# A change to a kernel

A Trainium2 kernel in raw Bass. Each change is traced through the code before it is run; then its result is given, and at the end why.

## The inputs

The reference program's inputs, by name, type and shape:

~~~text
L0_attn_x: float32 [8, 256, 128]
L0_attn_wq: float32 [128, 128]
L0_attn_wk: float32 [128, 128]
L0_attn_wv: float32 [128, 128]
L0_attn_wgq: float32 [128, 64]
L0_attn_wgk: float32 [128, 64]
L0_attn_wgv: float32 [128, 64]
L0_attn_r_out_w: float32 [64, 128]
L0_attn_gate_local_w: float32 [16, 8]
L0_attn_gate_remote_w: float32 [16, 8]
L0_attn_w_out: float32 [128, 128]
L0_ffn_Wg: float32 [128, 8]
L0_ffn_bg: float32 [8]
L0_ffn_W1: float32 [8, 128, 512]
L0_ffn_b1: float32 [8, 512]
L0_ffn_W2: float32 [8, 512, 128]
L0_ffn_b2: float32 [8, 128]
L0_c: float32 [8, 128]
L0_wmod: float32 [128, 768]
L1_attn_Wq: float32 [128, 128]
L1_attn_Wk: float32 [128, 128]
L1_attn_Wv: float32 [128, 128]
L1_attn_Wo: float32 [128, 128]
L1_ffn_w_gate: float32 [352, 128]
L1_ffn_w_up: float32 [352, 128]
L1_ffn_w_down: float32 [128, 352]
L1_c: float32 [8, 128]
L1_wmod: float32 [128, 768]
~~~

## The kernel

This version passes the check below. Parts that the changes do not touch are left out, as marked.

~~~python
from contextlib import ExitStack
import concourse.bass as bass
from concourse import mybir
ALU = mybir.AluOpType
ACT = mybir.ActivationFunctionType
BF16 = mybir.dt.bfloat16
F32 = mybir.dt.float32
I32 = mybir.dt.int32
F32R = mybir.dt.float32r
AX = mybir.AxisListType.X
P = 128
C = 128
B = 8
T = 2
H = 16
HD = 8
# ... lines 17 to 23 left out
PAD = 64
# ... lines 25 to 36 left out
def wait(eng, sem, value):
    if isinstance(value, int) and value <= 0:
        return
    eng.wait_ge(sem, value)
def settle(eng):
    eng.nop(nofuse=True)
class Chain:
    def __init__(self, eng, sem, start=0):
        self.eng, self.sem, self.n, self.it, self.per = eng, sem, start, None, 0
    def __call__(self, ins):
        ins.then_inc(self.sem, 1)
        self.n += 1
        self.eng.wait_ge(self.sem, self.n if self.it is None else self.it * self.per + self.n)
    def enter(self, it, first, per):
        self.it, self.per, self.at = it, per, self.n
        self.n -= first * per
    def leave(self, first, trips):
        took = self.n + first * self.per - self.at
        assert took == self.per, (self.sem, took, self.per)
        self.n = self.at + trips * self.per
# ... lines 57 to 67 left out
        for par in range(2):
# ... lines 69 to 75 left out
def first_stats(nc, dve, m, i):
    stats, mv = m["first_stats"], m["first_mv"]
    for t in range(T):
        last = nc.vector.bn_stats(stats[:, t, :], m["x"][:, t, :])
    last.then_inc(m["s_first_stats"], 1)
    dve.wait_ge(m["s_first_stats"], i + 1)
    settle(dve)
    for t in range(T):
        last = nc.vector.bn_aggr(mv[:, t, :], stats[:, t, :])
    last.then_inc(m["s_first_mv"], 1)
def first_rstd(nc, pool, m, i):
    mv, veps, rstd, shift = (m["first_" + n] for n in ("mv", "veps", "rstd", "shift"))
    pool.wait_ge(m["s_first_mv"], i + 1)
    settle(pool)
# ... lines 90 to 95 left out
def first_norm(nc, act, m, i):
    act.wait_ge(m["s_first_rstd"], i + 1)
    for t in range(T):
        nc.scalar.activation(m["first_xn"][:, t, :], m["x"][:, t, :], ACT.Identity, bias=m["first_shift"][:, t:t + 1],
                             scale=m["first_rstd"][:, t:t + 1])
def setup(nc, io, m, loads):
    with ExitStack() as ctx:
        def sb(name, shape, dt=F32):
            return ctx.enter_context(nc.sbuf_tensor(name, shape, dt))
        def sem(name):
            return ctx.enter_context(nc.semaphore(name))
# ... lines 107 to 119 left out
        s_con, s_c, s_wm, s_wq, s_w0, s_exp, s_pe, s_dve, s_chain, s_pool = [
            sem(n) for n in ["ld_const", "ld_c", "ld_wmod", "ld_wq0", "ld_w0", "c_exp_done", "pe_filled", "dve_done",
# ... lines 122 to 124 left out
        block = ctx.enter_context(nc.Block())
        @block.sync
        def _(sp):
# ... lines 128 to 135 left out
            for i, n in enumerate(["Wq", "Wk", "Wv", "Wo"]):
# ... lines 137 to 140 left out
        @block.scalar
        def _(act):
# ... lines 143 to 146 left out
            nc.scalar.activation(c_exp[:], c_sb[:], ACT.Exp, scale=-1.0).then_inc(s_exp, 1)
            act.dma_start(m["wgq"][:], io["L0_attn_wgq"]).then_inc(s_w0, 16)
# ... lines 149 to 155 left out
            act.dma_start(m["bg"][:], io["L0_ffn_bg"].rearrange("(a e) -> a e", a=1).to_broadcast([P, E])).then_inc(loads["ffn"], 16)
# ... lines 157 to 160 left out
        @block.gpsimd
        def _(pool):
            link = Chain(pool, s_pool)
            nc.gpsimd.memset(m["hT"][:], 0.0)
# ... lines 165 to 174 left out
        @block.vector
        def _(dve):
# ... lines 177 to 211 left out
            nc.vector.tensor_copy(m["WG"][:], ps[4][:, 0:32]).then_inc(s_dve, 1)
            dve.wait_ge(s_dve, 5)
        @block.tensor
# ... lines 215 to 232 left out
            last.then_inc(s_pe, 1)
            pe.wait_ge(s_dve, 3)
            nc.tensor.matmul(ps[4][:, 0:32], wqT0[:], G[:].rearrange("p a h -> p (a h)"), start=True, stop=True).then_inc(s_pe, 1)
def attention(nc, m, layer):
    L0 = layer == 0
    W = 32 if L0 else 64
    J = P // W
    KW = 2 * W
    FR = P // J
    NP = C // FR
# ... lines 243 to 249 stand in the diff
    GATE = (0, 2) if L0 else (6, 1)
    with ExitStack() as ctx:
        def sb(name, shape, dt=F32):
            return ctx.enter_context(nc.sbuf_tensor(f"a{layer}_{name}", shape, dt))
        def pb(name):
            return ctx.enter_context(nc.psum_tensor(f"a{layer}_{name}", [P, 512], F32))
        def sem(name):
            return ctx.enter_context(nc.semaphore(f"a{layer}_{name}"))
        stats = sb("stats", [P, T, 6])
        mv = sb("mv", [P, T, 2])
# ... lines 260 to 263 left out
        xn = sb("xn", [P, T, C])
        Km = [sb(f"Km{k}", [P, NP * T, 4, KW]) for k in range(2)]
        prob = sb("prob", [P, 4, 512])
        nmax = sb("nmax", [P, 2, 8])
        pT = sb("pT", [P, 2, 512])
        Osel = sb("Osel", [P, T, H, 9])
        coef = sb("coef", [P, 2, T, H])
        comb = sb("comb", [P, T, C])
        combT = sb("combT", [P, T, P])
        yg = sb("yg", [P, T, C])
# ... lines 274 to 280 stand in the diff
            recl = sb("recl", [P, LATH])
            rem = sb("rem", [P, T, 64])
            remT = sb("remT", [64, T, P])
            local = sb("local", [P, T, C])
            remote = sb("remote", [P, T, C])
        Qbd = [sb(f"Qbd{k}", [P, 4, T, P]) for k in range(2)]
        V_sb = [sb(f"V{k}", [P, 8 * 8 * 18 if L0 else 4 * H * 9]) for k in range(2)]
        V = [v[:].rearrange("p (w a e) -> p w a e", w=8, e=18) if L0 else v[:].rearrange("p (w h e) -> p w h e", w=4, e=9)
             for v in V_sb]
        hT, GV, con, identb, modT, x = (m[k] for k in ["hT", "GV", "con", "identb", "modT", "x"])
        wk, wv = (m["wk0"][:], m["wv0"][:]) if L0 else (m["w1T"][:, 0, :], m["w1T"][:, 1, :])
        wo = m["wo0"][:] if L0 else m["w1T"][:, 2, :]
        WqD = m["WqD0" if L0 else "WqD1"]
        gates_b = m["gates0"] if L0 else m["rows1"]
        ident = con[:, K_ID:K_ID + 128]
        bankS = [pb("S0"), pb("S1")]
        bankT = [pb("T0"), pb("T1")]
        bankO = [pb("O0"), pb("O1")]
        bankJ = [pb("J0"), pb("J1")]
        bank_of = {name: bankJ[i % 2] for i, name in enumerate(NAMES)}
        filled = {name: sem(f"{name}_filled") for name in NAMES}
        read = {name: sem(f"{name}_read") for name in NAMES}
# ... lines 303 to 311 stand in the diff
        block = ctx.enter_context(nc.Block())
        if L0:
            @block.sync
            def _(sp):
                sp.wait_ge(loads["mod"], 16)
                rows = m["mod_dram"].rearrange("b l (a j c) -> b l a j c", a=2, j=3)
                for a in range(2):
                    sp.dma_start(m["gates0"][:, :, C * a:C * a + C], rows[:, 0, a, 2, :].unsqueeze(0).to_broadcast([P, B, C]))\
                        .then_inc(loads["rows"], 16)
                sp.dma_start(m["rows1"][:], m["mod_dram"][:, 1, 2 * C:6 * C].unsqueeze(0).to_broadcast([P, B, 4 * C]))\
# ... lines 322 to 327 stand in the diff
        def kind(u):
            return u % NT == 1, (u % NT) // 2
        @block.gpsimd
        def _(pool):
            link = Chain(pool, s_pch)
            link.per_pair = 2 * (2 + L0)
            def rstd_of(b):
                pool.wait_ge(s_mv, b)
                wait(pool, s_xn, b - 1)
                settle(pool)
                nc.gpsimd.tensor_scalar_mul(negmean[:], mv[:, :, 0], -1.0)
# ... lines 339 to 355 stand in the diff
                p2 = pair[:].rearrange("p (n c) -> p n c", c=2)
                for i in range(2):
                    last = nc.gpsimd.tensor_tensor(pool4[:, i, :], p2[:, :, 0], p2[:, :, 1], ALU.add)
                last.then_inc(s_pool4, 1)
            def slot(b, k, par):
# ... lines 361 to 367 stand in the diff
                    wait(pool, s_comb, b - 1)
                    nc.gpsimd.tensor_tensor(local[:].rearrange("p t (h d) -> p (t h) d", d=HD),
                                            Osel[:, :, :, 0:8].rearrange("p t h d -> p (t h) d"),
                                            coef[:, 0].rearrange("p t h -> p (t h)").unsqueeze(2).to_broadcast([P, T * H, HD]),
                                            ALU.mult).then_inc(s_loc, 1)
                    pool.wait_ge(s_loc, b)
                    pool.wait_ge(read["R"], b)
                    wait(pool, filled["CT"], b - 1)
                    nc.gpsimd.tensor_tensor(comb[:], local[:], remote[:], ALU.add).then_inc(s_comb, 1)
                if k == GATE[0] and has(b - GATE[1], 0, B):
                    gb = b - GATE[1]
                    pool.wait_ge(read["Y"], gb + 1)
                    xt = x[:, bass.ds(T * gb, T), :]
                    nc.gpsimd.tensor_tensor(xt, xt, yg[:], ALU.add).then_inc(s_x, 1)
                if isinstance(b, int) and b == B and k == 2:
                    first_rstd(nc, pool, m, 2 * layer + 1)
            def prologue():
                for k in range(2):
                    last = nc.gpsimd.memset(V_sb[k][:], 0.0 if L0 else 1.0)
                if L0:
                    link(last)
                    for r in range(2):
                        for k in range(2):
                            last = nc.gpsimd.memset(V[k][64 * r:64 * r + 64, :, :, 9 * r + 8:9 * r + 9], 1.0)
# ... lines 392 to 396 left out
        @block.vector
        def _(dve):
            link = Chain(dve, s_dch)
            link.per_pair = 2 * (NU + 1 + (NT if L0 else 1))
            def stats_of(b):
                wait(dve, s_rstd, b - 1)
# ... lines 403 to 405 left out
                settle(dve)
                for t in range(T):
                    last = nc.vector.bn_aggr(mv[:, t, :], stats[:, t, :])
                last.then_inc(s_mv, 1)
            def spread_q(b, par, name):
                bank = bank_of[name]
                dve.wait_ge(filled[name], b + 1)
                for v in range(2 if L0 else 4):
                    var = 2 * int(name[1]) + v
                    src = bank[:, 256 * v:256 * v + 256] if L0 else bank[:, 256 * (v // 2):256 * (v // 2) + 256]
                    mask = con[:, K_Q0:K_Q0 + 128] if L0 else con[:, K_Q1 + 128 * (v % 2):K_Q1 + 128 * (v % 2) + 128]
                    last = nc.vector.tensor_tensor(Qbd[par][:, var, :, :], src.rearrange("p (t q) -> p t q", t=T),
                                                   mask.unsqueeze(1).to_broadcast([P, T, P]), ALU.mult)
                last.then_inc(read[name], 1)
            def latents(b, par):
                bank = bank_of["GB"]
                dve.wait_ge(filled["GB"], b + 1)
                nc.vector.tensor_tensor(GKm[par][:], bank[0:64, 0:NLAT].unsqueeze(1).to_broadcast([64, LATH, NLAT]),
                                        con[0:64, K_GK:K_GK + LATH].unsqueeze(2).to_broadcast([64, LATH, NLAT]), ALU.mult)
                for r in range(2):
                    last = nc.vector.tensor_scalar(
                        GV[par][64 * r:64 * r + 64, :, 9 * r:9 * r + 8],
                        bank[64 * r:64 * r + 64, 64:128].rearrange("p (a r d) -> p a r d", r=2, d=HD)[:, :, r, :],
                        0.25, None, ALU.mult)
                last.then_inc(read["GB"], 1)
            def softmax_shift(n, u, slot_of):
# ... lines 432 to 437 left out
                nc.vector.tensor_tensor(prob[:, slot_of, :].rearrange("p (h k) -> p h k", h=heads), s3,
                                        mx.unsqueeze(2).to_broadcast([P, heads, 512 // heads]), ALU.subtract).then_inc(s_shift, 1)
            def read_o(n, b, u):
                t = u // NT
                if not L0:
                    if u % NT != NT - 1:
                        return
                    dve.wait_ge(s_pv, n + 1)
                    for j in range(J):
                        o = bankO[t][W * j:W * j + W, 0:H * 18].rearrange("p (h j e) -> p h j e", j=J, e=9)[:, :, j, :]
                        last = nc.vector.tensor_copy(Osel[W * j:W * j + W, t, :, :], o)
# ... lines 449 to 452 left out
                if lat:
                    o = bankO[u % 2][:, 0:72].rearrange("p (h e) -> p h e", e=9)
                    link(nc.vector.reciprocal(recl[:], o[:, :, 8]))
                    wait(dve, filled["RT"], b)
                    nc.vector.tensor_tensor(rem[:, t, :].rearrange("p (h d) -> p h d", d=HD), o[:, :, 0:8],
                                            recl[:].unsqueeze(2).to_broadcast([P, LATH, HD]), ALU.mult).then_inc(s_oev, 1)
                    return
                wait(dve, s_loc, b)
                for j in range(J):
                    o = bankO[u % 2][W * j:W * j + W, 0:288].rearrange("p (a j e) -> p a j e", j=J, e=18)[:, :, j, :]
                    dst = Osel[W * j:W * j + W, t, 8 * g:8 * g + 8, :].rearrange("p (a r) e -> p a (r e)", r=2)
                    last = nc.vector.tensor_copy(dst, o)
                last.then_inc(s_oev, 1)
            def combine(b, par):
                dve.wait_ge(s_oev, NOE * (b + 1))
                if not L0:
                    link(nc.vector.reciprocal(coef[:, 0], Osel[:, :, :, 8]))
                    nc.vector.tensor_tensor(comb[:].rearrange("p t (h d) -> p (t h) d", d=HD),
                                            Osel[:, :, :, 0:8].rearrange("p t h d -> p (t h) d"),
# ... lines 472 to 478 stand in the diff
                nc.vector.reciprocal(coef[:], coef[:]).then_inc(s_coef, 1)
            def scale_remote(b):
                dve.wait_ge(s_coef, b + 1)
                dve.wait_ge(filled["R"], b + 1)
                wait(dve, s_comb, b)
                nc.vector.tensor_tensor(remote[:].rearrange("p t (h d) -> p t h d", d=HD),
                                        bank_of["R"][:, 0:256].rearrange("p (t h d) -> p t h d", t=T, d=HD),
                                        coef[:, 1].unsqueeze(3).to_broadcast([P, T, H, HD]), ALU.mult).then_inc(read["R"], 1)
            def gate_y(b):
                dve.wait_ge(filled["Y"], b + 1)
                wait(dve, s_x, b)
                nc.vector.tensor_tensor(yg[:], bank_of["Y"][:, 0:256].rearrange("p (t c) -> p t c", t=T),
                                        gates_b[:, b, 0:C].unsqueeze(1).to_broadcast([P, T, C]), ALU.mult).then_inc(read["Y"], 1)
            def slot(b, k, par):
                if L0 and k == 0 and isinstance(b, int) and b == 1:
                    dve.wait_ge(loads["rows"], 16 * 3)
                if k == GATE[0] and has(b - GATE[1], 0, B):
                    gate_y(b - GATE[1])
                n, ub, u, _ = near(b, k, 0)
                if has(ub, 0, B):
                    softmax_shift(n, u, (NU * par + u) % 4)
                if L0 and k == 3 and has(b - 1, 0, B):
                    scale_remote(b - 1)
                n3, ub3, u3, _ = near(b, k, 3)
                for name, jb in jobs(b, k if L0 else k - 1):
                    if name in ("Q0", "Q1"):
# ... lines 505 to 510 stand in the diff
                    combine(b - 1, 1 - par)
                if k == (3 if L0 else 5) and has(b, 0, B - 2):
                    stats_of(b + 2)
                if L0 and isinstance(b, int) and b == -1 and k == 4:
                    dve.wait_ge(s_turned, 1)
                    for j in range(2):
                        nc.vector.tensor_copy(m["WqD1"][:, :, j, :], bankT[0][:, 0:128].rearrange("p (g f) -> p g f", g=2))
                    nc.vector.tensor_copy(m["w1T"][:], bankT[0][:, 128:512].rearrange("p (w f) -> p w f", w=3))
                    nc.vector.tensor_copy(m["b1T"][:], bankT[1][:, 0:E * HC]).then_inc(s_taken, 1)
                if isinstance(b, int) and b == B and k == 1:
                    dve.wait_ge(s_x, 1)
# ... lines 522 to 525 left out
        @block.scalar
        def _(act):
            def normalise(b):
                act.wait_ge(s_rstd, b)
                wait(act, filled["T"], b)
                for t in range(T):
                    last = nc.scalar.activation(xn[:, t, :], x[:, T * b + t, :], ACT.Identity, bias=shift[:, t:t + 1],
                                                scale=rstd[:, t:t + 1])
                last.then_inc(s_xn, 1)
            def evacuate(b, par, name):
                bank = bank_of[name]
                act.wait_ge(filled[name], b + 1)
                if name == "T":
                    if L0:
                        wait(act, s_pool4, b)
                    last = nc.scalar.activation(hT[:, PAD:PAD + T * P], bank[:, 0:T * P], ACT.Identity,
                                                bias=modT[:, layer, 0, bass.ds(b, 1)], scale=modT[:, layer, 1, bass.ds(b, 1)])
                elif name == "K":
                    for s in range(4):
# ... lines 545 to 562 stand in the diff
                elif name == "CT":
                    last = nc.scalar.copy(combT[:], bank[:, 0:256].rearrange("p (t q) -> p t q", t=T))
                last.then_inc(read[name], 1)
            def slot(b, k, par):
                if k == 0 and has(b + 1, 1, B):
                    normalise(b + 1)
                if isinstance(b, int) and b == B and k == 4:
                    first_norm(nc, act, m, 2 * layer + 1)
                n1, ub1, u1, _ = near(b, k, 1)
                if has(ub1, 0, B):
                    act.wait_ge(s_tr, n1 + 1)
                    wait(act, s_pv, n1 - 1)
                    nc.scalar.copy(pT[:, u1 % 2, :], bankT[u1 % 2][:]).then_inc(s_pT, 1)
                if has(b, 0, B):
# ... lines 577 to 579 left out
                    nc.scalar.activation(prob[:, r, :], prob[:, r, :], ACT.Exp).then_inc(s_prob, 1)
                for at, name, db in JOBS:
                    if at == k and has(b + db, 0, B) and name not in ("Q0", "Q1", "GB", "R", "Y"):
# ... lines 583 to 586 left out
        @block.tensor
        def _(pe):
            def bank_free(b, i):
                if not isinstance(b, int):
                    q = (i - 2) % len(JOBS)
                    _, name, db = JOBS[q]
                    pe.wait_ge(read[name], b + db + (1 if q < i else 0))
                    return
                for q in range(i % 2, len(JOBS), 2):
                    _, name, db = JOBS[q]
                    if q != i:
                        wait(pe, read[name], max(0, min(B, b + db + (1 if q < i else 0))))
            def job(b, name):
                bank = bank_of[name]
                if name == "T":
                    first = isinstance(b, int) and b == 0
                    if not first:
                        pe.wait_ge(s_xn, b)
                    for t in range(T):
                        last = nc.tensor.transpose(bank[:, P * t:P * t + P], (m["first_xn"] if first else xn)[:, t, :], ident)
                elif name == "K":
                    pe.wait_ge(read["T"], b + 1)
                    for p in range(NP):
                        for j in range(J):
                            at = PAD + W * (j - 1)
                            rhs = hT[:, at:at + T * P].rearrange("p (t q) -> p t q", t=T)[:, :, 0:KW]
                            last = nc.tensor.matmul(bank[FR * j:FR * j + FR, T * KW * p:T * KW * (p + 1)],
                                                    wk[:, FR * p:FR * p + FR], rhs, start=True, stop=True)
                elif name[0] == "Q":
                    for v in range(2):
                        p = 2 * int(name[1]) + v
# ... lines 618 to 639 stand in the diff
                    settle(pe)
                    for t in range(T):
                        last = nc.tensor.transpose(bank[0:64, P * t:P * t + P], rem[:, t, :], ident)
                elif name == "R":
                    pe.wait_ge(read["RT"], b + 1)
                    for t in range(T):
                        last = nc.tensor.matmul(bank[:, C * t:C * t + C], remT[:, t, :], m["rout"][:], start=True, stop=True)
                elif name == "CT":
                    pe.wait_ge(s_comb, b + 1)
                    for t in range(T):
                        last = nc.tensor.transpose(bank[:, P * t:P * t + P], comb[:, t, :], ident)
                else:
                    pe.wait_ge(read["CT"], b + 1)
                    for t in range(T):
                        last = nc.tensor.matmul(bank[:, C * t:C * t + C], combT[:, t, :], wo, start=True, stop=True)
                last.then_inc(filled[name], 1)
            def scores(n, b, u, par):
                t = u // NT
                lat, g = kind(u) if L0 else (False, u % NT)
                if u == 0:
                    for name in ("K", "Q0", "Q1") if L0 else ("K", "Q0"):
                        pe.wait_ge(read[name], b + 1)
                if lat and t == 0:
                    pe.wait_ge(read["GA"], b + 1)
                    pe.wait_ge(read["GB"], b + 1)
                wait(pe, s_shift, n - 1)
                bank = bankS[u % 2]
                if lat:
                    mask = m["maskb"][:, 128 + 64 * t:192 + 64 * t].unsqueeze(1).to_broadcast([P, LATH, NLAT])
                elif L0:
                    mask = m["maskb"][:, 64 * t:64 * t + 64].unsqueeze(1).to_broadcast([P, 4, KW])
                else:
                    mask = m["maskb"][:, 256 + 128 * t:384 + 128 * t].unsqueeze(1).to_broadcast([P, 4, KW])
                if not L0 or lat:
                    nc.tensor.matmul(bank[:], identb[:], mask, start=True, stop=False)
                if lat:
                    last = nc.tensor.matmul(bank[:], GQT[par][:, t, :], GKm[par][:].rearrange("p h n -> p (h n)"), start=False, stop=True)
                elif L0:
                    for i in range(2):
                        p = 2 * g + i
                        nc.tensor.matmul(bank[:, 256 * i:256 * i + 256], identb[:], mask, start=True, stop=False)
                        last = nc.tensor.matmul(bank[:, 256 * i:256 * i + 256], Qbd[par][:, p, t, :],
                                                Km[par][:, T * p + t, :, :].rearrange("p s k -> p (s k)"), start=False, stop=True)
                else:
                    last = nc.tensor.matmul(bank[:], Qbd[par][:, g, t, :],
                                            Km[par][:, T * (g // 2) + t, :, :].rearrange("p s k -> p (s k)"), start=False, stop=True)
                last.then_inc(s_scores, 1)
            def turn(n, u, r):
                pe.wait_ge(s_prob, n + 1)
                wait(pe, s_pT, n - 1)
                for i in range(4):
                    last = nc.tensor.transpose(bankT[u % 2][:, P * i:P * i + P], prob[:, r, P * i:P * i + P], ident)
                last.then_inc(s_tr, 1)
            def values(n, b, u, par):
                t = u // NT
                lat, g = kind(u) if L0 else (False, u % NT)
# ... lines 696 to 703 stand in the diff
                    wait(pe, s_oev, T * b + t - 1)
                for i in range(4):
                    lhsT = pT[:, u % 2, P * i:P * i + P]
                    if lat:
                        out, rhs = bankO[u % 2][:, 18 * i:18 * i + 18], GV[par][:, i, :]
                    elif L0:
                        out, rhs = bankO[u % 2][:, 72 * i:72 * i + 72], V[par][:, 4 * t:4 * t + 4, 4 * g + i, :]
                    else:
                        h = 4 * g + i
                        out, rhs = bankO[t][:, 18 * h:18 * h + 18], V[par][:, 2 * t:2 * t + 2, h, :]
                    last = nc.tensor.matmul(out, lhsT, rhs, start=True, stop=True)
                last.then_inc(s_pv, 1)
            def slot(b, k, par):
                todo = [(i, name, b + db) for i, (at, name, db) in enumerate(JOBS) if at == k]
# ... lines 718 to 731 left out
                for step in range(2):
                    for i, name, jb in todo[step:step + 1]:
                        if has(jb, 0, B):
                            bank_free(b, i)
                            job(jb, name)
# ... lines 737 to 739 left out
def build(nc, io, out):
    with ExitStack() as ctx:
        def sb(name, shape, dt=F32):
            return ctx.enter_context(nc.sbuf_tensor(name, shape, dt))
        m = {
# ... lines 745 to 748 left out
            "wgq": sb("wgq", [P, 64]), "wgk": sb("wgk", [P, 64]), "wgv": sb("wgv", [P, 64]), "rout": sb("rout", [64, C]),
            "WG": sb("WG", [P, 32]), "WqD0": sb("WqD0", [P, 4, 4, 32]), "WqD1": sb("WqD1", [P, 2, 2, 64]),
# ... lines 751 to 753 left out
            "hT": sb("hT", [P, PAD + T * P + PAD]), "mhalf": sb("mhalf", [P, 2]),
# ... lines 755 to 772 left out
def experts(nc, io, m, loads):
    with ExitStack() as ctx:
        def sb(name, shape, dt=F32):
            return ctx.enter_context(nc.sbuf_tensor(f"e_{name}", shape, dt))
        def pb(name):
            return ctx.enter_context(nc.psum_tensor(f"e_{name}", [P, 512], F32))
        def sem(name):
            return ctx.enter_context(nc.semaphore(f"e_{name}"))
        stats, mv, veps, rstd = sb("stats", [P, T, 6]), sb("mv", [P, T, 2]), sb("veps", [P, T]), sb("rstd", [P, T])
        xn = sb("xn", [P, T, C])
        hTe = [sb(f"hT{k}", [P, T * P]) for k in range(2)]
        hTs = [[sb(f"hT{k}{part}", [P, T * P], F32R) for part in "hl"] for k in range(2)]
# ... lines 785 to 798 left out
        s_hid, s_gelu, s_y, s_acc, s_ff, s_fe, s_mv, s_rstd, s_xn, s_lg, s_ex, s_sel, s_x, s_dch, s_pch = [sem(n) for n in [
            "hidden_ready", "gelu_done", "y_ready", "accumulated", "front_filled", "front_read", "stats_ready", "rstd_ready",
            "xn_ready", "logits_ready", "exp_ready", "weights_ready", "x_updated", "dve_chain", "pool_chain"]]
        s_hTs, s_w1h, s_w1s = [sem(n) for n in ["features_split", "w1_high", "w1_split"]]
        NF = 4
        fronts = [(1, "T"), (2, "G"), (5, "ST"), (6, "B2")]
        job = {name: i for i, (_, name) in enumerate(fronts)}
        block = ctx.enter_context(nc.Block())
        @block.sync
        def _(sp):
            for i, n in enumerate(["w_gate", "w_up"]):
# ... lines 810 to 812 left out
        @block.gpsimd
        def _(pool):
            link = Chain(pool, s_pch)
            link.per_pair = 4
            def rstd_of(b):
                pool.wait_ge(s_mv, b)
                settle(pool)
                link(nc.gpsimd.tensor_scalar_add(veps[:], mv[:, :, 1], 1e-5))
                nc.gpsimd.tensor_tensor(rstd[:], veps[:], m["mhalf"][:, 0:T], ALU.pow).then_inc(s_rstd, 1)
            def update(b, par):
                pool.wait_ge(s_acc, E * (b + 1))
                wait(pool, s_x, b)
                link(nc.gpsimd.tensor_tensor(yg[:], acc[par][:], m["gates0"][:, b, C:2 * C].unsqueeze(1).to_broadcast([P, T, C]),
                                             ALU.mult))
                xt = x[:, bass.ds(T * b, T), :]
                nc.gpsimd.tensor_tensor(xt, xt, yg[:], ALU.add).then_inc(s_x, 1)
# ... lines 829 to 839 left out
        @block.vector
        def _(dve):
# ... lines 842 to 844 left out
            def stats_of(b):
                wait(dve, s_xn, b - 1)
# ... lines 847 to 849 left out
                settle(dve)
                for t in range(T):
                    last = nc.vector.bn_aggr(mv[:, t, :], stats[:, t, :])
                last.then_inc(s_mv, 1)
            def normalise(b):
                dve.wait_ge(s_rstd, b)
# ... lines 856 to 859 left out
                last.then_inc(s_xn, 1)
            def logits(b):
                dve.wait_ge(s_ff, NF * b + job["G"] + 1)
                wait(dve, s_ex, b)
                link(nc.vector.tensor_tensor(lg[:], bankF[:, 0:T * E].rearrange("p (t e) -> p t e", t=T),
                                             m["bg"][:].unsqueeze(1).to_broadcast([P, T, E]), ALU.add))
                link(nc.vector.tensor_reduce(top[:], lg[:], AX, ALU.max))
                nc.vector.tensor_tensor(lg[:], lg[:], top[:].unsqueeze(2).to_broadcast([P, T, E]), ALU.subtract).then_inc(s_fe, 1)
            def select(b, par):
# ... lines 869 to 871 left out
                link(nc.vector.tensor_tensor(prb[:], ex[:], tot[:].unsqueeze(2).to_broadcast([P, T, E]), ALU.mult))
                other = prb[:].unsqueeze(2).to_broadcast([P, T, E, E])
                own = prb[:].unsqueeze(3).to_broadcast([P, T, E, E])
# ... lines 875 to 878 left out
                link(nc.vector.tensor_tensor(eq2, eq2, con[:, K_TRI:K_TRI + E * E].unsqueeze(1).to_broadcast(flat), ALU.mult))
# ... lines 880 to 885 left out
                nc.vector.tensor_tensor(sel[par][:], prb[:], tot[:].unsqueeze(2).to_broadcast([P, T, E]), ALU.mult).then_inc(s_sel, 1)
            def accumulate(n, b, e, par):
                dve.wait_ge(s_y, n + 1)
                if e == 0:
                    dve.wait_ge(s_fe, NF * (b + 1))
                    wait(dve, s_x, b - 1)
# ... lines 892 to 905 left out
            def slot(b, k, par):
# ... lines 907 to 929 left out
                if isinstance(b, int) and b == B - 1 and k == 2:
                    dve.wait_ge(s_x, 1)
# ... lines 932 to 941 left out
        @block.scalar
        def _(act):
            def feed_h(b, par):
                act.wait_ge(s_ff, NF * b + 1)
                nc.scalar.activation(hTe[par][:], bankF[:, 0:T * P], ACT.Identity,
                                     bias=modT[:, 0, 3, bass.ds(b, 1)], scale=modT[:, 0, 4, bass.ds(b, 1)]).then_inc(s_fe, 1)
# ... lines 948 to 953 left out
            def high_weights(e):
                nc.scalar.copy(w1s[0][:, e], m["w1"][:, e]).then_inc(s_w1h, 1)
            def fronts_of(b, k, par):
                if k == 1:
                    feed_h(b, par)
                if k == 3:
                    act.wait_ge(s_fe, NF * b + job["G"] + 1)
                    wait(act, s_sel, b)
                    nc.scalar.activation(ex[:], lg[:], ACT.Exp).then_inc(s_ex, 1)
                if k == 5:
                    act.wait_ge(s_ff, NF * b + job["ST"] + 1)
                    nc.scalar.copy(selT[:], bankF[0:E, 0:T * P]).then_inc(s_fe, 1)
                if k == 6:
                    act.wait_ge(s_ff, NF * b + job["B2"] + 1)
                    wait(act, s_acc, E * (b - 1) + 1)
                    nc.scalar.copy(b2s[:], bankF[:, 0:T * C].rearrange("p (t c) -> p t c", t=T)).then_inc(s_fe, 1)
# ... lines 970 to 991 left out
        @block.tensor
        def _(pe):
            def front(b, par, name):
                i = job[name]
                wait(pe, s_fe, NF * b + i)
                if name == "T":
                    first = isinstance(b, int) and b == 0
                    if not first:
                        pe.wait_ge(s_xn, b)
                    for t in range(T):
                        last = nc.tensor.transpose(bankF[:, P * t:P * t + P], (m["first_xn"] if first else xn)[:, t, :], ident)
                elif name == "G":
# ... lines 1004 to 1006 left out
                elif name == "ST":
                    pe.wait_ge(s_sel, b + 1)
                    settle(pe)
# ... lines 1010 to 1015 left out
            def hidden(n, e, par):
                for c in range(HC):
                    wait(pe, s_gelu, HC * (n - 1) + c + 1)
                    for i, (pw, px) in enumerate(PRODUCTS):
# ... lines 1020 to 1030 left out
            def slot(b, k, par):
# ... lines 1032 to 1043 left out
                if has(b, 0, B - 1):
                    for at, name in fronts:
                        if at == k:
# ... lines 1047 to 1058 left out
class Chain2:
    def __init__(self, eng, sem, per_pair):
        self.eng, self.sem, self.n, self.it, self.per, self.per_pair = eng, sem, 0, None, 0, per_pair
    def mark(self, ins):
        ins.then_inc(self.sem, 1)
        self.n += 1
    def meet(self):
        self.eng.wait_ge(self.sem, self.n if self.it is None else self.it * self.per + self.n)
    enter, leave = Chain.enter, Chain.leave
class Quantiser:
    STEPS = 7
    def __init__(self, nc, ctx, name, n):
        def sb(s, shape):
            return ctx.enter_context(nc.sbuf_tensor(f"{name}_{s}", shape, F32))
# ... lines 1073 to 1077 left out
    def step(self, k, i, chain, src3):
# ... lines 1079 to 1085 left out
        elif k == 1:
            chain.mark(v.tensor_scalar(self.sc[:], self.sc[:], 1.0 / 6.0, 1e-12, ALU.mult, ALU.max))
        elif k == 2:
            chain.mark(v.reciprocal(self.rs[:], self.sc[:]))
        elif k == 3:
            v.scalar_tensor_tensor(self.v[:].rearrange("p (g k) -> p g k", k=16), src3, TIE,
                                   self.rs[:].unsqueeze(2).to_broadcast(blocks), ALU.mult, ALU.mult).then_inc(self.scaled, 1)
        elif k == 4:
            chain.eng.wait_ge(self.scaled, i + 1)
            chain.mark(v.tensor_scalar(self.mag[:].bitcast(I32), self.v[:].bitcast(I32), EXPONENT, None, ALU.bitwise_and))
        elif k == 5:
            chain.mark(v.tensor_scalar(self.mag[:], self.mag[:], 1.0, ROUND, ALU.max, ALU.mult))
        elif k == 6:
# ... lines 1099 to 1101 left out
    def rescale(self, eng, v, i, out):
        eng.wait_ge(self.rounded, i + 1)
        v.tensor_tensor(out.rearrange("p (g k) -> p g k", k=16), self.grid[:].rearrange("p (g k) -> p g k", k=16),
                        self.sc[:].unsqueeze(2).to_broadcast([P, self.n // 16, 16]), ALU.mult).then_inc(self.done, 1)
def quant_ffn(nc, m, loads, out):
    with ExitStack() as ctx:
        def sb(name, shape, dt=F32):
            return ctx.enter_context(nc.sbuf_tensor(f"q_{name}", shape, dt))
        def sem(name):
            return ctx.enter_context(nc.semaphore(f"q_{name}"))
# ... lines 1112 to 1129 left out
        (s_wT, s_wTe, s_xT, s_xTe, s_gu, s_sg, s_u, s_uT, s_uTe, s_y, s_yg, s_x, s_mv, s_rstd, s_xn, s_h, s_out, s_dch,
         s_pch) = [sem(n) for n in ["w_transposed", "w_ready", "x_transposed", "xT_ready", "gate_up_ready", "silu_ready", "u_ready",
                                    "u_transposed", "uT_ready", "y_ready", "yg_ready", "x_updated", "stats_ready", "rstd_ready",
                                    "xn_ready", "h_ready", "stored", "dve_chain", "pool_chain"]]
        block = ctx.enter_context(nc.Block())
        @block.sync
        def _(sp):
            for b in range(B):
                sp.wait_ge(s_x, b + 2)
                sp.dma_start(out[b].rearrange("(t p) f -> p t f", p=P), x[:, T * b:T * b + T, :]).then_inc(s_out, 16)
            sp.wait_ge(s_out, 16 * B)
        @block.gpsimd
        def _(pool):
            link = Chain(pool, s_pch)
            link.per_pair = 2 * 3
            def rstd_of(b):
                pool.wait_ge(s_mv, b)
                wait(pool, s_xn, b - 1)
                settle(pool)
# ... lines 1149 to 1151 left out
                nc.gpsimd.tensor_tensor(shift[:], rstd[:], negmean[:], ALU.mult).then_inc(s_rstd, 1)
            def modulate(b):
                first = isinstance(b, int) and b == 0
                if not first:
                    pool.wait_ge(s_xn, b)
                link(nc.gpsimd.tensor_tensor(xm[:], (m["first_xn"] if first else xn)[:], rows[:, b, 2 * C:3 * C].unsqueeze(1).to_broadcast([P, T, C]), ALU.mult))
                wait(pool, qx.scaled, b)
                nc.gpsimd.tensor_tensor(h[:], xm[:], rows[:, b, C:2 * C].unsqueeze(1).to_broadcast([P, T, C]), ALU.add)\
# ... lines 1160 to 1163 left out
            def slot(after, k, par):
# ... lines 1165 to 1173 left out
                if has(b, 1, B + 1):
                    pool.wait_ge(s_yg, b)
                    xt = x[:, bass.ds(T * (b - 1), T), :]
                    nc.gpsimd.tensor_tensor(xt, xt, yg[:], ALU.add).then_inc(s_x, 1)
            def prologue():
                nc.gpsimd.memset(yg[:], 0.0).then_inc(s_x, 1)
# ... lines 1180 to 1186 left out
        @block.vector
        def _(dve):
# ... lines 1189 to 1194 left out
            def stats_of(b):
                wait(dve, s_rstd, b - 1)
# ... lines 1197 to 1199 left out
                settle(dve)
                for t in range(T):
                    last = nc.vector.bn_aggr(mv[:, t, :], stats[:, t, :])
                last.then_inc(s_mv, 1)
# ... lines 1204 to 1207 left out
            def slot(after, k, par):
# ... lines 1209 to 1223 left out
                if has(b, 1, B + 1):
                    dve.wait_ge(s_y, b)
                    dve.wait_ge(s_x, b)
                    nc.vector.tensor_tensor(yg[:], bankY[:, 0:T * C].rearrange("p (t c) -> p t c", t=T),
                                            rows[:, b - 1, 3 * C:4 * C].unsqueeze(1).to_broadcast([P, T, C]), ALU.mult)\
# ... lines 1229 to 1235 left out
        @block.scalar
        def _(act):
            def normalise(b):
                act.wait_ge(s_rstd, b)
                wait(act, s_h, b)
                for t in range(T):
                    last = nc.scalar.activation(xn[:, t, :], x[:, T * b + t, :], ACT.Identity, bias=shift[:, t:t + 1],
                                                scale=rstd[:, t:t + 1])
                last.then_inc(s_xn, 1)
            def move_x(b):
                act.wait_ge(s_xT, b + 1)
                wait(act, s_gu, b)
                nc.scalar.copy(hqT[:], bankX[:, 0:T * P].rearrange("p (t q) -> p t q", t=T)).then_inc(s_xTe, 1)
# ... lines 1249 to 1251 left out
            def slot(after, k, par):
# ... lines 1253 to 1257 left out
                if has(b, 1, B + 1):
                    act.wait_ge(s_uT, b)
                    nc.scalar.copy(uT[:, 0:2], bankU[0][:].rearrange("p (c t q) -> p c t q", c=2, t=T))
                    nc.scalar.copy(uT[0:96, 2], bankU[1][0:96, 0:T * P].rearrange("p (t q) -> p t q", t=T)).then_inc(s_uTe, 1)
                if has(b, 0, B - 2):
                    move_x(b + 2)
            def prologue():
                normalise(1)
                act.wait_ge(s_wT, 1)
                for a in range(2):
                    nc.scalar.copy(wguT[:, a, :], bankU[a][:, 0:3 * P])
                nc.scalar.copy(wdT[:, 0:2, :], bankX[:, 0:2 * P].rearrange("p (c q) -> p c q", c=2))
                nc.scalar.copy(wdT[0:96, 2, :], bankX[0:96, 2 * P:3 * P]).then_inc(s_wTe, 1)
# ... lines 1271 to 1275 left out
        @block.tensor
        def _(pe):
# ... lines 1278 to 1290 left out
            def down(b):
                pe.wait_ge(qu.done, b + 1)
                for c, (at, w) in enumerate(FCH):
                    for t in range(T):
                        out = bankU[c // 2][0:w, 256 * (c % 2) + P * t:256 * (c % 2) + P * t + P]
                        last = nc.tensor.transpose(out, uq[:, FH * t + at:FH * t + at + w], ident)
# ... lines 1297 to 1300 left out
                for t in range(T):
                    for c, (at, w) in enumerate(FCH):
# ... lines 1303 to 1312 left out
            def prologue():
# ... lines 1314 to 1318 left out
                for c, (at, w) in enumerate(FCH):
                    last = nc.tensor.transpose(bankX[0:w, P * c:P * c + P], wdq[:, at:at + w], ident)
# ... lines 1321 to 1326 left out
def constants(np):
    k = np.zeros((P, K_END), np.float32)
    row = np.arange(P)[:, None]
    k[:, K_ID:K_ID + 128] = np.eye(P)
    def window(W, t):
        kk = np.arange(2 * W)[None, :]
        i = row % W
        ok = (kk > i) & (kk <= i + W)
        if t == 0:
            ok &= (row // W > 0) | (kk >= W)
        return np.where(ok, 0.0, NEG)
    for t in range(T):
        k[:, K_LOC0 + 64 * t:K_LOC0 + 64 * t + 64] = window(32, t)
        k[:, K_LAT + 64 * t:K_LAT + 64 * t + 64] = np.where(np.arange(64)[None, :] <= (P * t + row) // 4, 0.0, NEG)
        k[:, K_LOC1 + 128 * t:K_LOC1 + 128 * t + 128] = window(64, t)
    q = np.arange(P)[None, :]
    s = np.float32(HD) ** -0.5
    k[:, K_Q0:K_Q0 + 128] = (row // 32 == q // 32) * s
    for g in range(2):
        k[:, K_Q1 + 128 * g:K_Q1 + 128 * g + 128] = ((row // 64 == q // 64) & (row % 64 // 32 == g)) * s
    k[:, K_S:K_S + 4] = row % 32 // 8 == np.arange(4)[None, :]
    k[:, K_GK:K_GK + 8] = (row // 8 == np.arange(8)[None, :]) * 0.25
    k[:, K_H:K_H + 16] = row // 8 == np.arange(16)[None, :]
# ... lines 1350 to 1371 left out
~~~

## The check

Each version is built for the chip and then run in the instruction-level simulator with its race detector on. The run must end, and the outputs must be finite and agree with the reference within bounds. A version can fail by a data race, a semaphore race, a deadlock, NaN or inf, wrong values, a read of memory that it has not written, or a refusal by the build. The simulator fills memory that was never written with NaN and refuses most reads of bytes that still belong to an earlier tile.

## Change 1, to the kernel above

~~~diff
--- before.py
+++ after.py
@@ -243,7 +243,7 @@
     NU = 6 if L0 else 8
     NT = NU // T
     scale = float(HD) ** -0.5
-    JOBS = ([(0, "V1", 0), (0, "T", 1), (1, "K", 1), (1, "RT", -1), (2, "Q0", 1), (2, "R", -1), (3, "Q1", 1), (3, "GA", 1),
+    JOBS = ([(0, "GZ", 0), (0, "T", 1), (1, "K", 1), (1, "RT", -1), (2, "Q0", 1), (2, "R", -1), (3, "Q1", 1), (3, "GA", 1),
              (4, "V0", 1), (4, "CT", -1), (5, "GB", 1), (5, "Y", -1)] if L0 else
             [(0, "T", 1), (1, "K", 1), (2, "Q0", 1), (3, "CT", -1), (4, "V0", 1), (5, "Y", -1)])
     NAMES = [name for _, name, _ in JOBS]
@@ -274,7 +274,6 @@
         if L0:
             pair = sb("pair", [P, 2 * NLAT])
             pool4 = sb("pool4", [P, 2, NLAT])
-            hT2 = sb("hT2", [P, 8, 2, KW])
             GQT = [sb(f"GQT{k}", [64, T, P]) for k in range(2)]
             GKm = [sb(f"GKm{k}", [64, LATH, NLAT]) for k in range(2)]
             gz = [sb(f"gz{k}", [P, 2, T, H]) for k in range(2)]
@@ -303,9 +302,9 @@
         s_scores, s_shift, s_prob, s_tr, s_pT, s_pv, s_oev = [sem(n) for n in [
             "scores_ready", "shifted", "probs_ready", "probs_transposed", "pT_ready", "pv_done", "O_read"]]
         NOE = NU if L0 else T
-        s_mv, s_rstd, s_xn, s_pool4, s_rem, s_comb, s_x, s_loc, s_h2, s_coef = [sem(n) for n in [
-            "stats_ready", "rstd_ready", "xn_ready", "pooled_ready", "rem_ready", "comb_ready", "x_updated",
-            "local_done", "windows_ready", "coef_ready"]]
+        s_mv, s_rstd, s_xn, s_pool4, s_comb, s_x, s_loc, s_odd, s_coef = [sem(n) for n in [
+            "stats_ready", "rstd_ready", "xn_ready", "pooled_ready", "comb_ready", "x_updated",
+            "local_done", "odd_values_ready", "coef_ready"]]
         s_ones, s_dch, s_pch = sem("ones_set"), sem("dve_chain"), sem("pool_chain")
         s_turned, s_taken = sem("later_weights_transposed"), sem("later_weights_read")
         loads = m["loads"]
@@ -322,6 +321,14 @@
                     .then_inc(loads["rows"], 16)
         def jobs(b, k):
             return [(name, b + db) for at, name, db in JOBS if at == k and has(b + db, 0, B)]
+        def place_values(copy, par, r):
+            for block in range(J):
+                src = bank_of["V0"][W * block:W * block + W, 0:T * C].rearrange("p (t a r d) -> p t a r d", t=T, r=2, d=HD)
+                for half in (1, 0):
+                    windows = range(block + 1 - half, 2 * J, J)
+                    row = 64 * r + W * half
+                    last = copy(V[par][row:row + W, windows[0]::J, :, 9 * r:9 * r + 8], src[:, 0:len(windows), :, r, :])
+                    yield last
         def near(b, k, lag):
             away = (k - lag) // NU
             return NU * b + (k - lag), b + away, (k - lag) % NU, away
@@ -339,17 +346,8 @@
                 link(nc.gpsimd.tensor_scalar_add(veps[:], mv[:, :, 1], 1e-5))
                 link(nc.gpsimd.tensor_tensor(rstd[:], veps[:], m["mhalf"][:, 0:T], ALU.pow))
                 nc.gpsimd.tensor_tensor(shift[:], rstd[:], negmean[:], ALU.mult).then_inc(s_rstd, 1)
-            def windows_of(b):
+            def pool_of(b):
                 pool.wait_ge(read["T"], b + 1)
-                wait(pool, filled["V1"], b)
-                settle(pool)
-                for half in range(2):
-                    at = PAD - W + W * half
-                    last = nc.gpsimd.tensor_copy(hT2[:, :, :, W * half:W * half + W],
-                                                 hT[:, at:at + T * P].rearrange("p (w k) -> p w k", k=W).unsqueeze(2)
-                                                 .to_broadcast([P, 8, 2, W]))
-                last.then_inc(s_h2, 1)
-            def pool_of(b):
                 h2 = hT[:, PAD:PAD + T * P].rearrange("p (n c) -> p n c", c=2)
                 link(nc.gpsimd.tensor_tensor(pair[:], h2[:, :, 0], h2[:, :, 1], ALU.add))
                 wait(pool, filled["GB"], b)
@@ -361,7 +359,6 @@
                 if k == 0 and has(b + 1, 1, B):
                     rstd_of(b + 1)
                 if L0 and k == 1 and has(b + 1, 0, B):
-                    windows_of(b + 1)
                     pool_of(b + 1)
                 if L0 and k == 3 and has(b - 1, 0, B):
                     pool.wait_ge(s_coef, b)
@@ -472,7 +469,7 @@
                                             coef[:, 0].rearrange("p t h -> p (t h)").unsqueeze(2).to_broadcast([P, T * H, HD]),
                                             ALU.mult).then_inc(s_comb, 1)
                     return
-                dve.wait_ge(read["GA"], b + 1)
+                dve.wait_ge(read["GZ"], b + 1)
                 wait(dve, s_loc, b)
                 nc.vector.scalar_tensor_tensor(coef[:, 0], gz[par][:, 0], 1.0, Osel[:, :, :, 8], ALU.add, ALU.mult)
                 link(nc.vector.tensor_scalar_add(coef[:, 1], gz[par][:, 1], 1.0))
@@ -505,6 +502,11 @@
                         spread_q(jb, 1 - par, name)
                     if name == "GB":
                         latents(jb, 1 - par)
+                    if name == "V0" and L0:
+                        dve.wait_ge(filled["V0"], jb + 1)
+                        for last in place_values(nc.vector.tensor_copy, 1 - par, 1):
+                            pass
+                        last.then_inc(s_odd, 1)
                 if has(ub3, 0, B):
                     read_o(n3, ub3, u3)
                 if k == 2 and has(b - 1, 0, B):
@@ -545,18 +547,18 @@
                         last = nc.scalar.activation(Km[par][:, :, s, :], bank[:].rearrange("p (g k) -> p g k", k=KW), ACT.Copy,
                                                     scale=con[:, K_S + s:K_S + s + 1])
                 elif name[0] == "V" and L0:
-                    half = int(name[1])
-                    for r in range(2):
-                        last = nc.scalar.copy(
-                            V[par][64 * r:64 * r + 64, 4 * half:4 * half + 4, :, 9 * r:9 * r + 8],
-                            bank[64 * r:64 * r + 64, :].rearrange("p (w a r d) -> p w a r d", w=4, r=2, d=HD)[:, :, :, r, :])
+                    for i, last in enumerate(place_values(nc.scalar.copy, par, 0)):
+                        if i == 2 * J - 2:
+                            act.wait_ge(s_odd, b + 1)
                 elif name == "V0":
                     last = nc.scalar.copy(V[par].rearrange("p w h e -> p (w h) e")[:, :, 0:8],
                                           bank[:].rearrange("p (g d) -> p g d", d=HD))
                 elif name == "GA":
-                    nc.scalar.activation(GQT[par][:], bank[0:64, 0:256].rearrange("p (t q) -> p t q", t=T), ACT.Copy, scale=scale)
+                    last = nc.scalar.activation(GQT[par][:], bank[0:64, 0:256].rearrange("p (t q) -> p t q", t=T), ACT.Copy,
+                                                scale=scale)
+                elif name == "GZ":
                     wait(act, s_coef, b - 1)
-                    last = nc.scalar.activation(gz[par][:], bank[:, 256:320].rearrange("p (t a h) -> p a t h", t=T, a=2), ACT.Exp,
+                    last = nc.scalar.activation(gz[par][:], bank[:, 0:64].rearrange("p (t a h) -> p a t h", t=T, a=2), ACT.Exp,
                                                 scale=-1.0)
                 elif name == "RT":
                     last = nc.scalar.copy(remT[:], bank[0:64, 0:256].rearrange("p (t q) -> p t q", t=T))
@@ -618,22 +620,19 @@
                         last = nc.tensor.matmul(bank[:, 256 * v:256 * v + 256], WqD[:, p, :, :].rearrange("p j f -> p (j f)"),
                                                 hT[:, PAD:PAD + T * P], start=True, stop=True)
                 elif name[0] == "V":
-                    if L0:
-                        pe.wait_ge(s_h2, b + 1)
-                    for w in range(4):
-                        win = 4 * int(name[1]) + w
-                        at = PAD + W * (win - 1)
-                        lhsT = hT2[:, win].rearrange("p r k -> p (r k)") if L0 else hT[:, at:at + KW]
-                        last = nc.tensor.matmul(bank[:, C * w:C * w + C], lhsT, wv, start=True, stop=True)
+                    for w in range(T if L0 else 4):
+                        at = PAD + (P * w if L0 else W * (w - 1))
+                        last = nc.tensor.matmul(bank[:, C * w:C * w + C], hT[:, at:at + P], wv, start=True, stop=True)
                 elif name == "GB":
                     pe.wait_ge(s_pool4, b + 1)
                     nc.tensor.matmul(bank[0:64, 0:NLAT], m["wgk"][:], pool4[:, 0, :], start=True, stop=True)
                     last = nc.tensor.matmul(bank[:, 64:128], pool4[:].rearrange("p a n -> p (a n)"), m["wgv"][:],
                                             start=True, stop=True)
                 elif name == "GA":
-                    nc.tensor.matmul(bank[0:64, 0:256], m["wgq"][:], hT[:, PAD:PAD + T * P], start=True, stop=True)
+                    last = nc.tensor.matmul(bank[0:64, 0:256], m["wgq"][:], hT[:, PAD:PAD + T * P], start=True, stop=True)
+                elif name == "GZ":
                     for t in range(T):
-                        last = nc.tensor.matmul(bank[:, 256 + 32 * t:288 + 32 * t], hT[:, PAD + P * t:PAD + P * t + P], m["WG"][:],
+                        last = nc.tensor.matmul(bank[:, 32 * t:32 * t + 32], hT[:, PAD + P * t:PAD + P * t + P], m["WG"][:],
                                                 start=True, stop=True)
                 elif name == "RT":
                     pe.wait_ge(s_oev, NU * (b + 1) - 1)
@@ -696,8 +695,6 @@
                 pe.wait_ge(s_pT, n + 1)
                 if u == 0:
                     pe.wait_ge(read["V0"], b + 1)
-                if L0 and u == NT:
-                    pe.wait_ge(read["V1"], b + 1)
                 if L0:
                     wait(pe, s_oev, n - 1)
                 elif g == 0:
~~~

### Trace

**Step 1. Hunks in order.**
- JOBS: "V1" at index 0 becomes "GZ" (slot 0, db 0). The indices, and so the banks `bankJ[i % 2]`, stay.
- SBUF buffer `hT2` goes.
- Semaphores: `s_rem` and `s_h2` go, and `s_odd` comes. There are nine names for nine strings.
- New generator `place_values(copy, par, r)`: reads V0's bank, writes `V[par]`.
- Pool: `windows_of` goes with its waits. `pool_of` takes the `read["T"]` wait.
- DVE `combine`: waits `read["GZ"]` instead of `read["GA"]`.
- DVE slot: the r = 1 copies of V0, then `s_odd`.
- ACT: the r = 0 copies with a wait on `s_odd`. GA and GZ are evacuated separately.
- PE: V0 is 2 matmuls in layer 0. GZ gets its own job in columns 0:64.
- PE `values`: the `read["V1"]` wait goes.

**Step 2. Do the new copies put values where the old layout had them?** In layer 0, W = 32, J = 4 and KW = 64. V's view is 8 windows × 8 pairs × 18. Before, window w held tokens 32(w-1) to 32(w-1)+63 in rows 64r to 64r+63. Now the matmul for t = 0, 1 puts token 128t + p at partition p, columns 128t on.
- Block 0, half 1: `range(0, 8, 4)` = 0, 4, going to rows 64r+32. Tile 0 fills window 0 and tile 1 fills window 4. Correct.
- Block 0, half 0: windows 1, 5, rows 64r. Correct.
- Block 2, half 0: windows 3, 7. Correct.
- Block 3, half 1: windows 3, 7. Half 0: `range(4, 8, 4)` = 4 alone, and `src[:, 0:1]` is tile 0. Correct.

Column order `(t a r d)` gives head 2a + r, as before. The values agree.

**Step 3. Who writes window 0, half 0?** No copy does now. The prologue has `memset(V_sb[k][:], 0.0 if L0 else 1.0)` and then the ones in column `9 * r + 8`. Before, that block came from the zero pad of `hT` and was also zero. No later write touches it, so it is neither unwritten nor wrong.

**Step 4. Operands.** Each copy has 32 partitions starting at 0, 32, 64 or 96, one PSUM input and an SBUF F32 output. Free dimensions are 2 × 8 × 8 (or 1 × 8 × 8), three as in the old copy. Source and destination can start in different quadrants, for example 32·block to 64r. With a single input, the Vector page's hang over two SBUF inputs does not apply.

**Step 5. The removed Pool waits.** Did `wait(pool, filled["V1"], b)` protect `pair` as well as `hT2`? `pool_of(b)` writes `pair` after reads of it for b-1. It waits `read["T"]` ≥ b+1, and ACT's T evacuation did `wait(act, s_pool4, b)` first. `s_pool4` = b means the adds for b-1 have ended. For b = 0 there is no earlier reader; for b = 1, `s_pool4` ≥ 1. `pool4` keeps its wait on `filled["GB"]`. The link count per iteration remains 3.

**Step 6. Is hT still intact for GZ(b)?** GZ(b) reads `hT` in slot 0 and T(b+1) is the next job in that slot. ACT overwrites `hT` only after `filled["T"]`, attached to a later PE instruction; PE matmuls complete in program order. V0 and GA read in slots 4 and 3, before that. Closed.

**Step 7. gz and combine.** GZ(b) waits `s_coef` ≥ b-1, covering the reader of `gz[par]` from b-2. `combine(b)` runs in iteration b+1, slot 2, and waits `read["GZ"]` ≥ b+1. PE's `bank_free` for i = 0 in a dynamic iteration uses q = 10, GB: `read["GB"]` ≥ b+1. The order holds without a cycle.

**Step 8. s_odd, and is V0's bank released too soon?** The generator yields eight times. At i = 6, ACT has issued copy 6; it waits `s_odd` ≥ b+1 and then issues copy 7. `read["V0"]` sits on copy 7, so it covers DVE's eight reads too. For b = 0 the value is 1, for b = 7 it is 8. DVE reaches its copies after `softmax_shift` of the same slot and needs nothing from ACT's V0 evacuation. No deadlock.

**Step 9. Writes of V against readers and the memset.** `values` waits `read["V0"]` at u = 0, which covers all eight windows. DVE waits `filled["V0"]`, which follows earlier PE work; the exact slot of `values` is in left-out lines. DVE is a new writer after Pool's memset. The waiter on `s_ones` is in left-out lines, so no finding rests on it. ACT writes rows 0–63 and DVE rows 64–127, so the SBUF writes are disjoint.

**Step 10. V0's PSUM bank itself.** V0 is index 8, so `bankJ[0]`. Both engines start on the same event: `dve.wait_ge(filled["V0"], jb + 1)` and `act.wait_ge(filled[name], b + 1)`. ACT then reads `src[..., 0, :]` from partitions 0–31, 0–31, 32–63, 32–63 and so on; DVE reads `src[..., 1, :]` from the same partitions in the same order. Columns interleave in runs of 8 floats within 0:256 of one 2 KiB bank.

Does anything order ACT copies 0–6 against DVE copies 0–7? ACT's `s_odd` wait comes only after copy 6. DVE waits on no ACT semaphore after `filled["V0"]`. So the first seven ACT copies and all DVE copies are mutually unordered. Only ACT copy 7 is ordered.

Are two reads harmless? The Trainium skill's page on PSUM says no: two engines on one bank and 32-partition quadrant at once raise `PSUM_COLLISION`, ScalarE read with VectorE read included, disjoint columns included, and colliding readers mostly get wrong data. Both engines walk blocks 0, 1, 2, 3 from the same release, so they can meet in the same quadrant. The other printed J-bank jobs each use one evacuating engine, so this sharing is new.

**Step 11. Remaining places.** Layer 1's V0 keeps four matmuls over `hT[:, at:at + P]` with KW = 128 = P, and DVE skips it by `and L0`. GA now assigns `last` before the common `then_inc`. Both close.

**Step 12. Weighing.** Layout, counts and buffer reuse hold. The one fault on the printed lines is the unordered access of ScalarE and VectorE to V0's bank, first met at V0(0) in iteration -1, slot 4. The doubt is whether the detector counts read against read as a conflict; otherwise the version should pass. The forecast is a PSUM bank conflict reported as a data race.

Verdict before the run: it fails with a data race (chance of passing: 42 in 100).

### Result

The version failed with a data race.

~~~text
PsumBankConflict: PSUM bank conflict (core 0): Activation READ(a0_J0) and the earlier DVE READ(a0_J0) both use PSUM bank 6, partitions 0-31, and nothing orders them: the earlier instruction is DVE instruction #43 and engine Activation is only synchronized with DVE instructions through #41.
Prior Instruction I-429 : DVE TensorCopy out=[dt.float32@a0_V0_set+73881:[[1152, 32], [576, 2], [18, 8], [1, 8]]] in=[dt.float32@a0_J0_set+8:[[512, 32], [16, 16], [1, 8]]] 
Current Instruction I-1188 : ACT TensorCopy wait:S[a0_V0_filled]>=1 out=[dt.float32@a0_V0_set+36864:[[1152, 32], [576, 2], [18, 8], [1, 8]]] in=[dt.float32@a0_J0_set:[[512, 32], [16, 16], [1, 8]]] 
~~~

## Trying a fix

Step 10 found this fault. Output offset 36864 is row 32, window 0: ScalarE's copy 0, partitions 0-31. 73881 is row 64, window 1, column 9: DVE's second copy, #43, beyond synchronized #41. Waiting on `s_odd` before copy 0 closes every pair.

~~~diff
--- before.py
+++ after.py
@@ -548,7 +548,7 @@
                                                     scale=con[:, K_S + s:K_S + s + 1])
                 elif name[0] == "V" and L0:
-                    for i, last in enumerate(place_values(nc.scalar.copy, par, 0)):
-                        if i == 2 * J - 2:
-                            act.wait_ge(s_odd, b + 1)
+                    act.wait_ge(s_odd, b + 1)
+                    for last in place_values(nc.scalar.copy, par, 0):
+                        pass
                 elif name == "V0":
                     last = nc.scalar.copy(V[par].rearrange("p w h e -> p (w h) e")[:, :, 0:8],
~~~

`s_odd` rises with DVE's last copy, so all eight DVE reads precede all eight ScalarE reads, and `read["V0"]` on ScalarE's last copy still covers both before PE refills the bank. The wait only moves ahead of copies on which DVE does not depend, so no new cycle or count arises. The remaining risk is a second fault hidden by the early stop, for example in the new GZ job or around left-out lines. Chance of passing: 87 in 100.

The patched version passed the check.

The run confirms that the patched version passes with all eight DVE reads of V0's bank before ScalarE's first; it was not run on a chip. The patch cures the fault. It gives up the overlap of ScalarE's first seven copies with DVE's, also where the two would be in different quadrants, but keeps the split between the engines.

## Why change 1 failed

The deciding rule comes from the message and the Trainium skill's page on PSUM alike: two engines may not be in one bank and quadrant at once, even for two reads. In the passing kernel ScalarE alone evacuated V0 and V1, so these reads needed no wait between engines. On a chip the failing version would be expected to end with status 1004 whenever the copies meet; this was not run on a chip.

The trace in hindsight. Step 10 decided it: "the first seven ACT copies and all DVE copies are mutually unordered". The forecast place, V0(0), agrees with the message's printed wait for at least 1.

The result settles the doubt of step 12: the checker does count a read against a read.

Recounts agree: nine semaphore names, eight yields, index 8 for V0, q = 10 for GB, three Pool links per iteration.

Step 9 left the slot of `values` and the waiter on `s_ones` to left-out lines; no finding rested on them. The trace named no second fault, and the patched version passed without showing one.

To carry over. When two engines use one PSUM bank, check for each 32-partition quadrant that both touch that waits order every access of the one against every access of the other, not merely the last, even if both only read and their columns are disjoint. Accesses in different quadrants of the bank need no such wait.
